# A change to a kernel

A Trainium2 kernel in raw Bass. Each change is traced through the code before it is run; then its result is given, and at the end why.

## The inputs

From the reference program:

~~~python
kernel_name = 'mk_gps_d1_gnn_r32_a7fd4b'
~~~

The reference program's inputs, by name, type and shape:

~~~text
x: float32 [10000, 512]
src: int32 [10000]
dst: int32 [10000]
L0_gnn_label: int32 [1]
L0_gnn_W1_l: float32 [512, 512]
L0_gnn_W1_r: float32 [512, 512]
L0_gnn_b1: float32 [512]
L0_gnn_W2_l: float32 [512, 512]
L0_gnn_W2_r: float32 [512, 512]
L0_gnn_b2: float32 [512]
L0_mix_w_qkv: float32 [512, 1536]
L0_mix_proj_mat: float32 [8, 64, 64]
L0_mix_w_proj: float32 [512, 512]
L0_mix_b_proj: float32 [512]
L0_ffn_Wr: float32 [512, 8]
L0_ffn_br: float32 [8]
L0_ffn_W1: float32 [8, 512, 64]
L0_ffn_b1: float32 [8, 64]
L0_ffn_W2: float32 [8, 64, 512]
L0_ffn_b2: float32 [8, 512]
~~~

## The kernel

This version passes the check below. Parts that the changes do not touch are left out, as marked.

~~~python
from contextlib import ExitStack
import concourse.bass as bass
from concourse import mybir
P = 128
D = 512
KC = D // P
TG = 4
GROUP = TG * P
N = 10000
NG = 4 * -(-N // (4 * GROUP))
NP = NG * GROUP
NT = NG * TG
PAIRS = NG // 2
TRASH = NP - P
HEADS, HD = 8, 64
EXP, EH = 8, 64
SLOTS = 21
AW = 520
# ... lines 19 to 21 left out
REG = NP + 2 * P
XT = (NP + EXP * (P - 1)) // P
CH = 13
RING = 5
# ... lines 26 to 33 left out
def need(eng, sem, value):
    if not (isinstance(value, int) and value <= 0):
        eng.wait_ge(sem, value)
def active(t, lag, count):
    return not isinstance(t, int) or 0 <= t - lag < count
def turns(eng, body, tail, head=1, last=0, skip=0):
    for k in range(skip, 8 * head):
        body(k // 8, k % 8)
    with eng.Fori(head, PAIRS - last) as it:
        for k in range(8):
            body(it, k)
    for k in range(8 * last):
        body(PAIRS - last + k // 8, k % 8)
    for k in range(tail):
        body(PAIRS, k)
def group_turns(eng, body, tail, head=1, last=0):
    for b in range(2 * head):
        body(b // 2, b % 2)
    with eng.Fori(head, PAIRS - last) as it:
        for b in range(2):
            body(it, b)
    for b in range(2 * last):
        body(PAIRS - last + b // 2, b % 2)
    for b in range(tail):
        body(PAIRS + b // 2, b % 2)
# ... lines 59 to 72 stand in the diff
          wr, br, f1, fb1, f2, fb2, ident_in, tri_in, bmask_in, hmask_in, trash_in, expand_in,
          consts_in, pad_in, out):
    with ExitStack() as ctx:
        def sb(name, shape, dt=F32):
            return ctx.enter_context(nc.sbuf_tensor(name, shape, dt))
        def sem(name):
            return ctx.enter_context(nc.semaphore(name))
        def split_d(name, shape):
            return [nc.dram_tensor(f"{name}_{n}_d", shape, F32) for n in ("high", "low")]
        w1l_d, w2r_d, f2_d = (split_d(w, [P, KC * D]) for w in ("w1l", "w2r", "f2"))
        hT_d = nc.dram_tensor("hT_d", [NG, P, KC * GROUP], F32)
        q_d = nc.dram_tensor("q_d", [NG, P, KC * GROUP], F32)
        r_d = nc.dram_tensor("r_d", [NG, P, KC * GROUP], F32)
        agg1_d = nc.dram_tensor("agg1_d", [NP, AW], F32)
        agg2_d = nc.dram_tensor("agg2_d", [NP, D], F32)
        y_d = nc.dram_tensor("y_d", [NP, D], F32)
        part_d = nc.dram_tensor("part_d", [NG, P, TG * D], F32)
        b2_d = nc.dram_tensor("b2_d", [2, EXP * D], F32)
        xs_d = nc.dram_tensor("xs_d", [EXP * REG, AW], F32)
        agg1_g = agg1_d.ap().rearrange("(g p j) w -> g p (j w)", p=P, j=TG)
        agg2_g = agg2_d.ap().rearrange("(g p j) w -> g p (j w)", p=P, j=TG)
# ... lines 94 to 149 left out
        order, idn = cst[:, 824:824 + XT], cst[:, 1040:1040 + NT]
        before, allp = word("r_before", 1120, [P], F32R), word("r_all", 912, [P], F32R)
# ... lines 152 to 161 left out
        past, gone = at("x_past", 13, shape=[P, EXP - 1, XT]), at("x_gone", 13.3125, shape=[P, EXP - 1, XT])
        tabf = at("x_table_f", 13.625, shape=[P, 2, XT])
        tabE, tabS = (at(f"x_table{i}", 13.75 + 0.0625 * i, dt=I32, shape=[P, XT]) for i in range(2))
        xs, xo = at("x_rows", 5, shape=[P, 16, AW]), at("x_out", 10, shape=[P, 4, D])
        xn = at("x_xn", 2.25, shape=[P, 2, D])
        xT_, xhs = at("x_xnT", 2.75, shape=[P, 2, KC, P]), at("x_h", 3.875, shape=[P, 2, P])
        xid = at("x_id", 4, dt=I32, shape=[P, 4, 8])
# ... lines 169 to 173 left out
        G = sb("G", [P, 4, D])
        G_low = nc.alloc_sbuf_tensor_at("G_low", [P, 4, D], F32R, offset=nc.sbuf_base - 4 * D * 4)
        S = sb("S", [P, 4, P], F32R)
# ... lines 177 to 207 left out
        e_gh, e_gl = sem("edge_sources_high"), sem("edge_sources_low")
        e_mm, e_o, e_sc = sem("edge_summed"), sem("edge_sums_out"), sem("edge_scattered")
# ... lines 210 to 231 left out
        m_ph, m_ht, m_x, m_st = (pair(n) for n in ("mix_phi_in", "mix_hT_in", "mix_x_in", "mix_stored"))
# ... lines 233 to 235 left out
        m_p, m_po = sem("mix_product"), sem("mix_part")
# ... lines 237 to 244 left out
        x_in = [sem(f"x_rows_in{k}") for k in range(8)]
        x_sc = [sem(f"x_scattered{k}") for k in range(4)]
        x_xn, x_tr, x_ev = sem("x_xn"), sem("x_transposed"), sem("x_xnT")
        x_h, x_hs, x_ht = sem("x_hidden"), sem("x_hidden_bias_and_rows"), sem("x_hidden_turned")
        x_r, x_rl, x_y, x_o = sem("x_relu_high"), sem("x_relu_low"), sem("x_product"), sem("x_out")
        s_past = {}
        for e in (nc.vector, nc.gpsimd, nc.tensor):
            s_past[e.engine] = sem(f"wait_passed_{len(s_past)}")
        block = ctx.enter_context(nc.Block())
        def prepared(eng):
            eng.drain().then_inc(s_prep, 1)
            eng.wait_ge(s_prep, 5)
        def need_apart(eng, sem, value):
            need(eng, sem, value)
            if not isinstance(value, int):
                eng.sem_inc(s_past[eng.engine], 1)
        def flat(buf, b=0):
            return buf[:, b].rearrange("p c n -> p (c n)").bitcast(F32)
        def chunks(psum):
            return psum[:, :].rearrange("p (c n) -> p c n", c=KC)
        def low_half(eng, out_, full, high):
            return eng.tensor_tensor(out_, full, high.bitcast(F32), ALU.subtract)
        def kpn(w):
            return w.rearrange("(c p) n -> p c n", p=P)
        LAG = ({"gather": 2, "stats": 4, "norm": 5, "build": 5, "high": 5, "sum": 6, "scatter": 7},
# ... lines 270 to 276 stand in the diff
        def edge_steps(turn, k):
            t = 8 * turn + k
            if isinstance(t, int) and t < 32:
                return mix_edges[t]
            return [lagged(turn, k, -ahead)] if active(t, -ahead, NT + 5) else []
        def item(ph, turn, k, what):
            lag = LAG[ph][what]
            t = 8 * turn + k
            if not active(t, lag, NT):
                return None
            turn_l, kk = lagged(turn, k, lag)
            return t - lag, turn_l, kk // 4, kk % 4
        def edge_load(sp, ph, turn, b):
            g = 2 * turn + b
            need(sp, e_s, ph * NT + 4 * g - 4)
            need(sp, e_gl, ph * NT + 4 * g - 4)
            for to, of in ((esrc[:, b, :], src_g[g]), (edst[:, b, :], dst_g[g]),
                           (erow[:, b, :], dst_row[g].to_broadcast([P, GROUP]))):
                sp.dma_start(to, of).then_inc(e_in[b], 16)
        def gather(pool, ph, i, turn, b, j, table):
            if j == 0:
                need_apart(pool, e_in[b], 48 * (ph * PAIRS + turn + 1))
            need_apart(pool, e_mm, ph * NT + i - 3)
            pool.indirect_dma_start(G[:, j, :], None, table,
                                    bass.IndirectOffsetOnAxis(ap=esrc[:, b, j:j + 1], axis=0)
                                    ).then_inc(e_g[j], 16)
        def edge_gather(pool, ph, turn, k, table, skip=0):
            it = item(ph, turn, k, "gather")
            if it and not (isinstance(it[0], int) and it[0] < skip):
                gather(pool, ph, *it, table)
        def edge_scatter(pool, ph, turn, k, agg, width):
            it = item(ph, turn, k, "scatter")
            if it:
                i, _, _, j = it
                if ph == 0 and isinstance(i, int) and i == 0:
                    pool.wait_ge(s_z1, 16 * NG)
                need_apart(pool, e_o, ph * NT + i + 1)
                need_apart(pool, e_sc, 16 * (ph * NT + i))
                pool.indirect_dma_start(agg, bass.IndirectOffsetOnAxis(ap=eidx[:, j, 0:1], axis=0),
                                        O[:, j, 0:width], None, compute_op=ALU.add).then_inc(e_sc, 16)
        def edge_build(dve, ph, turn, k):
            it = item(ph, turn, k, "build")
            if not it:
                return
            i, turn1, b, j = it
            u, ug = ph * NT + i + 1, ph * NG + 2 * turn1 + b
            if j == 0:
                dve.wait_ge(e_in[b], 48 * (ph * PAIRS + turn1 + 1))
# ... lines 325 to 328 left out
            need(dve, e_mm, u - 4)
            need(dve, e_sc, 16 * (u - 4))
            row = erow[:, b, j:GROUP:TG]
            dve.scalar_tensor_tensor(Sj[:, :], row, dstf[:, b, j:j + 1], tri[:, :], ALU.is_equal,
                                     ALU.mult, accum_out=cnt[:, j:j + 1]).then_inc(e_cnt, 1)
            dve.tensor_scalar(S[:, j, :], row, dstf[:, b, j:j + 1], 0.0, ALU.is_equal, ALU.add,
# ... lines 335 to 342 left out
        def edge_pe(pe, ph, turn, k, psum):
            it = item(ph, turn, k, "sum")
            if it:
                i, _, _, j = it
                pe.wait_ge(e_s, ph * NT + i + 1)
                need(pe, e_o, ph * NT + i)
                pe.wait_ge(e_gl, ph * NT + i + 1)
                pe.matmul(psum, S[:, j, :], G_high[:, j % 2, :], start=True, stop=False)
                pe.matmul(psum, S[:, j, :], G_low[:, j, :], start=False, stop=True).then_inc(e_mm, 1)
        def edge_out(act, ph, turn, k, psum):
            it = item(ph, turn, k, "sum")
            if it:
                i, _, _, j = it
                act.wait_ge(e_mm, ph * NT + i + 1)
                need(act, e_sc, 16 * (ph * NT + i - 3))
                act.copy(O[:, j, 0:D], psum).then_inc(e_o, 1)
        def edge_high(act, ph, turn, k):
            it = item(ph, turn, k, "high")
            if it:
                i, turn1, b, j = it
# ... lines 363 to 366 left out
                need(act, e_mm, ph * NT + i - 1)
                act.copy(G_high[:, j % 2, :], G[:, j, :]).then_inc(e_gh, 1)
        def edge_low(pool, ph, turn, k):
            it = item(ph, turn, k, "high")
            if it:
                i, _, _, j = it
                pool.wait_ge(e_gh, ph * NT + i + 1)
                low_half(pool, G_low[:, j, :], G[:, j, :], G_high[:, j % 2, :]).then_inc(e_gl, 1)
# ... lines 375 to 386 left out
        def _(sp):
# ... lines 388 to 409 left out
            def nodes(turn, k):
                t, b, j = 8 * turn + k, k // 4, k % 4
                g = 2 * turn + b
                if active(t, 7, NT):
                    turn7, k7 = lagged(turn, k, 7)
                    b7, j7 = k7 // 4, k7 % 4
                    for phase, buf, done in ((q_d, qbuf, a_qphi), (r_d, rbuf, a_re)):
                        sp.wait_ge(done, t - 6)
                        sp.dma_start(phase[2 * turn7 + b7].rearrange("p (c n) -> p c n", c=KC)[:, j7, :],
                                     buf[:, 0, j7, :]).then_inc(a_qr[j7], 16)
                if active(g, 0, NG) and j == 0 and not (isinstance(g, int) and g < 2):
                    edge_load(sp, 0, turn, b)
                if active(g, -1, NG) and j == 2 and not (isinstance(g, int) and g < 1):
                    turn1, b1_ = lagged(turn, b, -1, 2)
# ... lines 424 to 429 left out
                if isinstance(t, int) and t in split_end:
# ... lines 431 to 439 left out
                if isinstance(t, int) and t == NT - 2:
# ... lines 441 to 458 left out
            sp.wait_ge(e_sc, 16 * NT)
            for b in range(2):
                sp.dma_start(bagg[:, b].rearrange("p j w -> p (j w)"), agg1_g[b]).then_inc(b_agg[b], 16)
            def hidden(turn, b):
                g = 2 * turn + b
                end = isinstance(g, int) and g == NG
                if active(g, 1, NG):
# ... lines 466 to 469 left out
                    if active(g, -1, NG):
                        hid_in(*lagged(turn, b, -1, 2))
# ... lines 472 to 479 left out
                if isinstance(g, int) and g == 2:
# ... lines 481 to 483 left out
                if isinstance(g, int) and g == 3:
                    sp.dma_start(flat(phq[0]), q_d[0]).then_inc(m_ph[0], 16)
            group_turns(sp, hidden, 1, head=2, last=1)
            for b in range(2):
                sp.wait_ge(b_yst[b], 16 * PAIRS)
# ... lines 489 to 497 left out
            def mix(turn, k):
                b, j = k // 4, k % 4
                g = 2 * turn + b
                known = isinstance(g, int)
                if active(g, 1, NG) and j == 0 and not (known and g < 3):
                    turn1, b1_ = lagged(turn, b, 1, 2)
                    sp.wait_ge(m_p, 4 * (g - 2))
                    sp.dma_start(flat(hT, b1_), hT_d[g - 1]).then_inc(m_ht[b1_], 16)
                if j == 1:
                    if active(g, 3, NG):
                        sp.wait_ge(m_po, 4 * (g - 2))
                        sp.dma_start(part_d[g - 3], flat(mx_, 1 - b)).then_inc(m_st[1 - b], 16)
                    if active(g, 1, NG) and not (known and g < 3):
                        turn1, b1_ = lagged(turn, b, 1, 2)
                        sp.wait_ge(m_st[b1_], 16 * turn1)
                        sp.dma_start(flat(mx_, b1_), x_g[g - 1]).then_inc(m_x[b1_], 16)
                if active(g, -1, NG) and j == 2 and not (known and g < 1):
                    turn1, b1_ = lagged(turn, b, -1, 2)
                    sp.wait_ge(m_qz, 4 * g)
                    sp.dma_start(flat(phq[b1_]), q_d[2 * turn1 + b1_]).then_inc(m_ph[b1_], 16)
                for turn_e, ke in edge_steps(turn, k):
                    if ke % 4 == 2:
                        turn1, b1_ = lagged(turn_e, ke // 4, -1, 2)
                        g1 = 2 * turn1 + b1_
                        if active(g1, 0, NG) and not (isinstance(g1, int) and g1 < 2):
                            edge_load(sp, 1, turn1, b1_)
                if known and g == 3 and j == 3:
                    sp.wait_ge(s_craw, 16 * 3)
                    for to, of in ((wrs[:, :, :], kpn(wr)), (brc[0:EXP, :], br),
                                   (b1s[:, :, :].rearrange("p e h -> p (e h)"), fb1.to_broadcast([P, EXP * EH]))):
                        sp.dma_start(to, of).then_inc(s_craw, 16)
                if known and g == 5 and j == 3:
                    sp.wait_ge(s_b2, 3)
                    for n in range(2):
                        sp.dma_start(b2_d.ap()[n:n + 1].rearrange("a (e n) -> (a e) n", e=EXP),
                                     b2s[LOW * n:LOW * n + EXP, :].bitcast(F32)).then_inc(s_craw, 16)
                if known and g == 6 and j == 3:
                    sp.wait_ge(s_craw, 16 * 8)
                    for n in range(2):
                        sp.dma_start(W2b[HD + n:HD + n + 1, :, :].rearrange("p e n -> p (e n)").bitcast(F32),
                                     b2_d.ap()[n:n + 1]).then_inc(s_f, 16)
                        w2_in(W2b, 0, n, f2_d[1])
            turns(sp, mix, 5, head=4, last=1)
            def part_in(g, k):
                sp.dma_start(rp[k][:, :, :].rearrange("p j n -> p (j n)"), part_d[g]).then_inc(r_in[k], 16)
            def agg_in(g, k):
                sp.dma_start(ra[k][:, :, :].rearrange("p j n -> p (j n)"), agg2_g[g]).then_inc(r_in[k], 16)
# ... lines 545 to 562 stand in the diff
                    sp.wait_ge(r_x2, 13 * (g - 3) - 2)
                    part_in(g, k)
                    agg_in(g, k)
                if g == 17:
                    sp.dma_start(pad[:, :], pad_in).then_inc(r_pad, 16)
                    sp.dma_start(W1x[:, 0:EXP * KC * EH], f1).then_inc(s_f, 16)
                if g == 16:
                    for twice in range(2):
                        for odd in range(2):
                            w2_in(W2a, twice, odd, f2_d[0])
            group_steps(route, 0)
            sp.wait_ge(r_pad, 16)
            sp.wait_ge(r_tb, 1)
            for e in range(EXP):
                end = sp.value_load(runi[0:1, e:e + 1], min_val=0, max_val=EXP * REG - P)
                sp.dma_start(xs_d[bass.ds(end, P), :], pad[:, :]).then_inc(r_pad, 16)
            for k in range(RING):
# ... lines 580 to 592 stand in the diff
        def _(pool):
            pool.memset(zs[:, :].bitcast(F32), 0.0)
            pool.memset(E[:, :, :].bitcast(F32), 0.0)
            pool.memset(zero[:, :], 0.0).then_inc(s_zero, 1)
            pool.memset(O[:, :, :], 0.0)
            pool.memset(nhalf[:, :], -0.5)
            pool.memset(mv[:, :, :], 1.0)
            pool.memset(ones[:, :], 1.0)
            pool.memset(acc[:, :], 0.0)
            for j in range(TG):
                gather(pool, 0, j, 0, 0, j, x)
            prepared(pool)
            def split(i, q):
                high, lo, full = split_parts(i, q)
                pool.wait_ge(s_hi, 4 * i + q + 1)
                low_half(pool, lo, full, high).then_inc(s_split, 1)
            def nodes(turn, k):
                t = 8 * turn + k
                slot = 2 * (k % 2)
                if active(t, 0, NT + 4):
                    need_apart(pool, a_s2, t + 1)
# ... lines 614 to 619 left out
                if active(t, 2, NT):
                    turn2, k2 = lagged(turn, k, 2)
# ... lines 622 to 625 left out
                if active(t, 4, NT):
                    rows = 128 if not (isinstance(t, int) and t - 4 >= NT - TG) else (N - (NP - GROUP)) // TG
# ... lines 628 to 633 left out
                if isinstance(t, int) and t in quarter:
                    split(*quarter[t])
            turns(pool, nodes, 7, head=5)
            pool.wait_ge(e_sc, 16 * NT)
            for b in range(2):
                pool.wait_ge(b_yst[b], 16 * PAIRS)
            pool.wait_ge(s_z2, 16 * NG)
            def mix(turn, k):
                t = 8 * turn + k
                for te in edge_steps(turn, k):
                    edge_low(pool, 1, *te)
                    edge_gather(pool, 1, *te, y_d.ap())
                    edge_scatter(pool, 1, *te, agg2_d.ap(), D)
            turns(pool, mix, 8, head=4, last=1)
            pool.wait_ge(e_sc, 16 * 2 * NT)
            def route(g):
                k, k3 = g % RING, (g - 3) % RING
                if active(g, 3, NG):
                    pool.wait_ge(r_ch, CH * (g - 2))
                    for j in range(TG):
                        pool.indirect_dma_start(xs_d.ap(), bass.IndirectOffsetOnAxis(ap=place[:, k3, j, 0:1], axis=0),
                                                rows[:, k3, j, :], None).then_inc(r_sc[k3], 16)
                if active(g, 0, NG):
                    pool.wait_ge(r_x2, 13 * (g + 1))
                    pool.tensor_scalar(veps[:, :], rows[:, k, :, D + 1], EPS, None, ALU.add)
                    pool.tensor_scalar(rows[:, k, :, D + 2], rows[:, k, :, D], -1.0, None, ALU.mult).then_inc(r_v, 1)
                    pool.wait_ge(r_v, 3 * g + 1)
                    pool.tensor_tensor(rows[:, k, :, D + 1], veps[:, :], nhalf[:, :], ALU.pow).then_inc(r_v, 1)
                    pool.wait_ge(r_v, 3 * g + 2)
# ... lines 663 to 676 stand in the diff
                act.wait_ge(k_pe, i + 1)
                act.copy((Wk if i < KC else Wq)[0][:, 0, i % KC, :], bank[i][:, :]).then_inc(k_hi, 1)
            act.wait_ge(s_w, 16 * (len(consts) + 2))
            act.wait_ge(s_zero, 1)
            for o in (0, LOW):
                act.copy(E[o:o + HEADS, :, :].rearrange("e c p -> e (c p)"), low[o:o + HEADS, 0, :])
            prepared(act)
            def nodes(turn, k):
                t, b, j = 8 * turn + k, k // 4, k % 4
                if active(t, 4, NT):
                    act.wait_ge(a_phi, t - 3)
                    need(act, a_T, t - 5)
                    act.copy(aph[0][:, k % 2, :], low[:, k % 4, :]).then_inc(a_ph, 1)
                if active(t, 2, NT):
                    turn2, k2 = lagged(turn, k, 2)
                    act.wait_ge(a_xn, t - 1)
                    need(act, a_T, t - 5)
                    act.copy(axr[0][:, 0, k2 % 4, :], ax[:, k2 // 4, k2 % 4, :]).then_inc(a_xh, 1)
                if active(t, 6, NT):
                    turn6, k6 = lagged(turn, k, 6)
                    qr = qbuf[:, 0, k6 % 4, :]
# ... lines 698 to 712 left out
                if active(t, 2, NT):
                    turn2, k2 = lagged(turn, k, 2)
# ... lines 715 to 722 left out
                if active(t, 6, NT):
                    turn6, k6 = lagged(turn, k, 6)
# ... lines 725 to 727 left out
                if isinstance(t, int) and t in quarter:
# ... lines 729 to 753 left out
            def hidden(turn, b):
# ... lines 755 to 761 left out
                if active(g, 1, NG):
                    turn1, b1_ = lagged(turn, b, 1, 2)
# ... lines 764 to 777 left out
            def mix(turn, k):
# ... lines 779 to 787 left out
                if active(t, 3, NT):
                    turn3, kk = lagged(turn, k, 3)
                    act.wait_ge(m_qz, t - 2)
                    need(act, m_p, 4 * (2 * turn3 + kk // 4 - 1))
                    act.copy(mqz[0][:, kk // 4, kk % 4, :], low[:, kk % 4, :]).then_inc(m_qh, 1)
                if active(t, 4, NT):
                    turn4, kk = lagged(turn, k, 4)
                    if kk % 4 == 0:
                        act.wait_ge(m_ht[kk // 4], 16 * (turn4 + 1))
# ... lines 797 to 802 left out
                if isinstance(t, int) and t == 16:
# ... lines 804 to 806 left out
            act.wait_ge(b_yst[1], 16 * (PAIRS - 1))
            for j, steps in enumerate(((0, 1), (2, 3), (4,), ())):
                y_out(PAIRS - 1, 1, j)
# ... lines 810 to 812 left out
            def route(g):
# ... lines 814 to 821 left out
                                   ).then_inc(r_xn, 1)
                def turned(j):
                    i = 4 * (g - 1) + j
                    act.wait_ge(r_tr, i + 1)
                    need(act, r_l, i - 1)
                    act.copy(rxT[:, j % 2, :, :], chunks(bank[j % 2])).then_inc(r_ev, 1)
                if active(g, 1, NG):
                    normal(0)
                    normal(1)
                    turned(0)
                if active(g, 2, NG):
                    act.wait_ge(r_ch, CH * (g - 2) + 2)
                    act.activation(te[:, :], td[:, :], ACT.Exp).then_inc(r_e, 1)
                if active(g, 1, NG):
                    normal(2)
                    turned(1)
                    normal(3)
                    turned(2)
                    turned(3)
                    act.wait_ge(r_l, 4 * g)
                    need(act, r_l2, g - 2)
# ... lines 843 to 850 stand in the diff
                    act.copy(xT_[:, b, :, :], chunks(bank[b])).then_inc(x_ev, 1)
                if active(s, 6, XT):
                    act.wait_ge(x_ht, s - 5)
                    need(act, x_y, s - 7)
# ... lines 855 to 865 stand in the diff
            for i in range(2 * KC):
                dve.wait_ge(k_hi, i + 1)
                w = Wk if i < KC else Wq
                low_half(dve, w[1][:, 0, i % KC, :], bank[i][:, :], w[0][:, 0, i % KC, :]).then_inc(k_lo, 1)
            dve.wait_ge(s_w, 16 * (len(consts) + 2))
            dve.tensor_tensor(bias[:, :], bias[:, :], low[:, 1, :], ALU.add)
            prepared(dve)
            def nodes(turn, k):
                t, b, j = 8 * turn + k, k // 4, k % 4
                slot = 2 * (k % 2)
                edge = item(0, turn, k, "stats")
                if active(t, 0, NT + 4):
                    need(dve, a_s2, t)
                if active(t, 0, NT):
                    if j == 0:
                        dve.wait_ge(a_x[b], 16 * (turn + 1))
                    dve.bn_stats(st[:, :], ax[:, b, j, :]).then_inc(a_s1, 1)
                if edge:
                    i, turn4, b4, j4 = edge
                    dve.wait_ge(e_g[j4], 16 * (2 * turn4 + b4 + 1))
                    dve.bn_stats(est[:, :], G[:, j4, :]).then_inc(e_st, 1)
                need(dve, a_s3, t - 1)
                if active(t, 0, NT):
                    need_apart(dve, a_s1, t + 1)
                    last = dve.bn_aggr(mv[:, slot, :], st[:, :])
                if edge:
                    need_apart(dve, e_st, t - 3)
# ... lines 893 to 900 left out
                if active(t, 1, NT):
                    turn1, k1 = lagged(turn, k, 1)
# ... lines 903 to 922 left out
                if active(t, 2, NT):
                    turn2, k2 = lagged(turn, k, 2)
# ... lines 925 to 951 left out
            def mean(turn, b):
# ... lines 953 to 959 left out
                dve.tensor_copy(rdeg[:, bass.ds(4 * g, TG)], rd[:, b, :])
# ... lines 961 to 963 left out
            def hidden(turn, b):
                g = 2 * turn + b
                if isinstance(g, int) and g == 0:
# ... lines 967 to 972 left out
                if active(g, -1, NG):
                    mean(*lagged(turn, b, -1, 2))
# ... lines 975 to 989 left out
            def mix(turn, k):
# ... lines 991 to 995 left out
                if active(t, 3, NT):
                    turn3, kk = lagged(turn, k, 3)
# ... lines 998 to 1002 left out
                if active(t, 9, NT):
                    turn9, kk = lagged(turn, k, 9)
# ... lines 1005 to 1007 left out
                    dve.wait_ge(m_p, t - 8)
                    dve.tensor_tensor(xr, bank[4 + kk % 2][:, :], xr, ALU.add).then_inc(m_po, 1)
                if active(t, 4, NT):
                    turn4, kk = lagged(turn, k, 4)
# ... lines 1012 to 1022 left out
                if isinstance(t, int) and t == 17:
# ... lines 1024 to 1034 left out
            def each(row):
                return row[:, None, :].to_broadcast([P, TG, EXP])
            def route(g):
                k, k3 = g % RING, (g - 3) % RING
                n = CH * (g - 2)
                def x2(j):
                    if not active(g, 0, NG):
                        return
                    i = 13 * g + 3 * j + 1
                    row = rows[:, k, j, 0:D]
                    if j == 0:
                        dve.tensor_copy(rd[:, g % 2, :], rdeg[:, bass.ds(4 * g, TG)]).then_inc(r_x2, 1)
                        need(dve, r_sc[k], 64 * (g // RING))
                        dve.wait_ge(r_in[g % 4], 32 * (g // 4 + 1))
                        dve.wait_ge(r_x2, 13 * g + 1)
                    dve.scalar_tensor_tensor(row, ra[g % 4][:, j, :], rd[:, g % 2, j:j + 1], rp[g % 4][:, j, :],
                                             ALU.mult, ALU.add).then_inc(r_x2, 1)
                    dve.wait_ge(r_x2, i + 1)
                    dve.bn_stats(st[:, :], row).then_inc(r_x2, 1)
                    dve.wait_ge(r_x2, i + 2)
                    dve.bn_aggr(rows[:, k, j, D:D + 2], st[:, :]).then_inc(r_x2, 1)
# ... lines 1056 to 1065 left out
                    dve.tensor_reduce(m2[:, :], sc[:, :, :], axis=mybir.AxisListType.X, op=ALU.max).then_inc(r_ch, 1)
                    dve.wait_ge(r_ch, n + 5)
                    dve.tensor_tensor(onehot[:, :, :], over(m2), each(rev), ALU.is_equal).then_inc(r_ch, 1)
                def places():
                    n = CH * (g - 3)
                    dve.tensor_copy(rows[:, k3, :, D + 4], idn[:, bass.ds(4 * (g - 3), TG)])
                    dve.wait_ge(r_rk, g - 2)
                    dve.tensor_tensor(pos[:, :, :], bank[6][:, 0:TG * EXP].rearrange("p (j e) -> p j e", j=TG),
                                      each(run), ALU.add).then_inc(r_ch, 1)
                    dve.wait_ge(r_e, g - 2)
                    dve.reciprocal(rt[:, :], te[:, :]).then_inc(r_ch, 1)
                    dve.wait_ge(r_ch, n + 7)
                    dve.tensor_tensor(pos[:, :, :], pos[:, :, :], onehot[:, :, :].bitcast(F32), ALU.mult
                                      ).then_inc(r_ch, 1)
                    dve.wait_ge(r_ch, n + 8)
                    dve.tensor_tensor(rows[:, k3, :, D + 3], te[:, :], rt[:, :], ALU.mult).then_inc(r_ch, 1)
                    dve.wait_ge(r_ch, n + 9)
                    dve.tensor_reduce(pf[:, :], pos[:, :, :], axis=mybir.AxisListType.X, op=ALU.add).then_inc(r_ch, 1)
                    dve.tensor_tensor(run[:, :], run[:, :], bank[6][:, 64:64 + EXP], ALU.add).then_inc(r_ch, 1)
                    dve.wait_ge(r_ch, n + 11)
                    dve.tensor_copy(place[:, k3, :, 0], pf[:, :]).then_inc(r_ch, 1)
# ... lines 1087 to 1095 stand in the diff
                    best()
                x2(3)
            group_steps(route, 3)
            def made(n, ins):
                ins.then_inc(r_tb, 1)
                dve.wait_ge(r_tb, n)
            one = slice(0, 1)
            dve.wait_ge(r_ch, CH * NG)
            made(1, dve.tensor_copy(runi[one, :], run[one, :]))
            made(2, dve.scalar_tensor_tensor(cn[one, :], run[one, :], P - 1.0, first[one, :], ALU.add, ALU.subtract))
            made(3, dve.tensor_scalar(nt[one, :], cn[one, :], 7, None, ALU.arith_shift_right))
            made(4, dve.tensor_copy(ntf[one, :], nt[one, :]))
            made(5, dve.tensor_copy(until[one, 0:1], ntf[one, 0:1]))
            for e in range(1, EXP - 1):
                made(5 + e, dve.tensor_tensor(until[one, e:e + 1], until[one, e - 1:e], ntf[one, e:e + 1], ALU.add))
            made(12, dve.tensor_scalar(jump[one, :], ntf[one, :], -float(P), float(REG), ALU.mult, ALU.add))
            wide = [1, EXP - 1, XT]
            made(13, dve.tensor_tensor(past[one, :, :], order[one, None, :].to_broadcast(wide),
                                       until[one, 0:EXP - 1, None].to_broadcast(wide), ALU.is_ge))
            made(14, dve.tensor_tensor(gone[one, :, :], past[one, :, :],
                                       jump[one, 0:EXP - 1, None].to_broadcast(wide), ALU.mult))
            made(15, dve.tensor_reduce(tabf[one, 0, :], past[one, :, :].rearrange("p e u -> p u e"),
                                       axis=mybir.AxisListType.X, op=ALU.add))
            made(16, dve.tensor_reduce(tabf[one, 1, :], gone[one, :, :].rearrange("p e u -> p u e"),
                                       axis=mybir.AxisListType.X, op=ALU.add))
            made(17, dve.scalar_tensor_tensor(tabf[one, 1, :], order[one, :], float(P), tabf[one, 1, :],
                                              ALU.mult, ALU.add))
# ... lines 1123 to 1143 stand in the diff
                                      bank[2 + b][:, None, 0:EH].to_broadcast([P, 2, EH]),
                                      b1s[:, bass.ds(e, 1), :].to_broadcast([P, 2, EH]), ALU.add).then_inc(x_hs, 1)
                if active(s, 6, XT):
                    dve.wait_ge(x_r, s - 5)
# ... lines 1148 to 1154 stand in the diff
            for i in range(2 * KC):
                w = wkTs if i < KC else wqTs
                for c in range(KC):
                    last = pe.matmul(bank[i][:, c * P:(c + 1) * P], w[:, 0, c, (i % KC) * P:(i % KC + 1) * P],
                                     blockP[:, c, :], start=True, stop=True)
                last.then_inc(k_pe, 1)
            prepared(pe)
            pe.wait_ge(s_w, 16 * (len(consts) + 2))
            THREE = ((0, 0), (0, 1), (1, 0))
            def product(out_, lhs, rhs, start=True, stop=True, fourth=None):
                for c in range(KC):
                    if c == KC - 1 and fourth:
                        pe.wait_ge(*fourth)
                    for i, (l, r) in enumerate(THREE):
                        last = pe.matmul(out_, lhs(l, c), rhs(r, c), start=start and c == 0 and i == 0,
                                         stop=stop and c == KC - 1 and i == 2)
                return last
            def turn_tile(psum, row):
                for c in range(KC):
                    last = pe.transpose(psum[:, c * P:(c + 1) * P], row[:, c * P:(c + 1) * P], ident[:, :])
                return last
            def nodes(turn, k):
                t = 8 * turn + k
                if active(t, 6, NT):
                    turn6, k6 = lagged(turn, k, 6)
# ... lines 1180 to 1186 left out
                if item(0, turn, k, "sum"):
                    need(pe, a_tl, t - 2 if not isinstance(t, int) else min(t - 2, NT))
                edge_pe(pe, 0, turn, k, bank[5][:, :])
                if active(t, 3, NT):
                    turn3, k3 = lagged(turn, k, 3)
                    b3, j3 = k3 // 4, k3 % 4
# ... lines 1193 to 1196 left out
                if active(t, 2, NT):
                    turn2, k2 = lagged(turn, k, 2)
# ... lines 1199 to 1202 left out
                if active(t, 6, NT):
                    if isinstance(t, int) and t == 6:
# ... lines 1205 to 1208 left out
                if active(t, 5, NT):
# ... lines 1210 to 1212 left out
                    first = isinstance(t, int) and t == 5
                    final = isinstance(t, int) and t == NT + 4
# ... lines 1215 to 1250 left out
            def hidden(turn, b):
# ... lines 1252 to 1261 left out
                if active(g, 0, NG):
                    if isinstance(g, int) and g == 0:
# ... lines 1264 to 1279 left out
            def spread(turn, k):
                t = 8 * turn + k
                if active(t, 2, NT):
                    turn2, k2 = lagged(turn, k, 2)
# ... lines 1284 to 1302 left out
            def mix(turn, k):
                t, b, j = 8 * turn + k, k // 4, k % 4
                late = isinstance(t, int) and t == 8
# ... lines 1306 to 1311 left out
                if active(t, 8, NT):
                    turn8, kk = lagged(turn, k, 8)
# ... lines 1314 to 1321 left out
                    product(pp, lambda n, c: mqz[n][:, b8, c, cols], lambda n, c: M[n][:, 0, c, :],
                            start=False).then_inc(m_p, 1)
# ... lines 1324 to 1358 left out
                    for j in range(1, TG):
                        pe.matmul(bank[6][:, EXP * j:TG * EXP], allp[:, :], chosen[:, 0:EXP * (TG - j)],
                                  start=False, stop=j == TG - 1)
                    for j in range(TG):
                        last = pe.matmul(bank[6][:, 64:64 + EXP], allp[:, :], onehot[:, j, :],
                                         start=j == 0, stop=j == TG - 1)
                    last.then_inc(r_rk, 1)
                if active(g, 2, NG):
                    turn_logits()
                if active(g, 1, NG):
                    turn_row(0)
                    turn_row(1)
                    logits(0)
                    turn_row(2)
                    logits(1)
                if active(g, 2, NG):
                    rank()
                if active(g, 1, NG):
                    turn_row(3)
                    logits(2)
                    logits(3)
# ... lines 1380 to 1390 stand in the diff
                              W2a[:, bass.ds(e, 1), :].rearrange("p a n -> p (a n)"), start=True, stop=False)
                    pe.matmul(bank[7 - b][:, :], xh[0:HD + 2, 1 - b, 1, :],
# ... lines 1393 to 1400 stand in the diff
                        last = pe.matmul(bank[3 - b][:, 0:P], xT_[:, 1 - b, c, :],
                                         W1x[:, bass.ds(e * (KC * EH) + c * EH, P)], start=c == 0, stop=c == KC - 1)
                    last.then_inc(x_h, 1)
                if active(s, 5, XT):
                    pe.wait_ge(x_hs, s - 4)
                    need(pe, x_rl, s - 6)
                    pe.transpose(bank[5 - b][:, 0:P], xhs[:, 1 - b, :], ident[:, :]).then_inc(x_ht, 1)
                if active(s, 1, XT):
# ... lines 1409 to 1415 stand in the diff
    import numpy as np
    import concourse.bacc as bacc
    from concourse.bass_utils import run_bass_kernel_spmd
    def lay(a):
        return np.ascontiguousarray(a)
    p = np.arange(P)
    xp = np.zeros((NP, D), np.float32)
    xp[:N] = x
    srcp = np.zeros(NP, np.int32)
    srcp[:N] = src
    dstp = (TRASH + np.arange(NP) // TG % P).astype(np.int32)
    dstp[:N] = dst
    qkv = np.asarray(L0_mix_w_qkv)
    assert NP - N <= GROUP and N % TG == 0
    consts = np.zeros((P, CW), np.float32)
    consts[:, 0:P] = p[:, None] < p[None, :]
    consts[:, P:2 * P] = 1.0
    consts[:, 296:304] = EXP - np.arange(EXP)
    consts[:, 304:312] = np.arange(EXP) * REG
    consts[:, 824:824 + XT] = np.arange(XT)
# ... lines 1436 to 1468 left out
    out = nc.dram_tensor("out", (NP + XT * P, D), F32, kind="ExternalOutput").ap()
# ... lines 1470 to 1472 left out
~~~

## The check

Each version is built for the chip and then run in the instruction-level simulator with its race detector on. The run must end, and the outputs must be finite and agree with the reference within bounds. A version can fail by a data race, a semaphore race, a deadlock, NaN or inf, wrong values, a read of memory that it has not written, or a refusal by the build. The simulator fills memory that was never written with NaN and refuses most reads of bytes that still belong to an earlier tile.

## Change 1, to the kernel above

~~~diff
--- before.py
+++ after.py
@@ -59,14 +59,9 @@
 def group_steps(body, tail):
     for g in range(NG + tail):
         body(g)
-def tile_turns(eng, body, tail):
-    for k in range(16):
-        body(0, k)
-    with eng.Fori(1, XT // 16) as it:
-        for k in range(16):
-            body(it, k)
-    for k in range(XT % 16 + tail):
-        body(XT // 16 + k // 16, k % 16)
+def tile_steps(body, tail):
+    for s in range(XT + tail):
+        body(s)
 def lagged(turn, k, lag, per=8):
     return turn + (k - lag) // per, (k - lag) % per
 def build(nc, x, src, dst, w1lT, w1rT, b1, w2lT, w2rT, b2, wqT, wkT, wv, pmat, wproj, bproj,
@@ -270,7 +265,7 @@
                {"gather": 0, "build": 2, "high": 2, "sum": 3, "scatter": 4})
         mix_edges, done = [], 0
         for t in range(32):
-            now = 0 if t < 6 else 1 + (t in (12, 20, 28))
+            now = 0 if t < 6 else 1 + (t in (10, 14, 18, 22, 26, 30))
             mix_edges.append([(s // 8, s % 8) for s in range(done, done + now)])
             done += now
         ahead = done - 32
@@ -545,18 +540,21 @@
             sp.wait_ge(m_st[0], 16 * (PAIRS - 1))
             sp.wait_ge(m_qz, NT)
             part_in(0, 0)
+            sp.wait_ge(e_mm, 2 * NT)
+            part_in(1, 1)
+            sp.wait_ge(e_sc, 16 * 2 * NT)
+            agg_in(0, 0)
             mix(PAIRS, 5)
+            sp.wait_ge(m_p, NT - TG)
+            agg_in(1, 1)
             mix(PAIRS + 1, 1)
             sp.wait_ge(m_p, NT)
+            agg_in(2, 2)
+            agg_in(3, 3)
             part_in(3, 3)
-            sp.wait_ge(e_gl, 2 * NT)
-            sp.wait_ge(m_st[0], 16 * PAIRS)
-            part_in(1, 1)
             sp.wait_ge(m_st[1], 16 * PAIRS)
             part_in(2, 2)
-            sp.wait_ge(e_sc, 16 * 2 * NT)
-            for k in range(4):
-                agg_in(k, k)
+            sp.wait_ge(m_st[0], 16 * PAIRS)
             def route(g):
                 k = g % 4
                 if g >= 4:
@@ -580,13 +578,11 @@
                 sp.wait_ge(r_sc[k], 16 * NT // RING)
             sp.wait_ge(r_pad, 16 * (EXP + 1))
             sp.wait_ge(r_tb, TB)
-            def expert(turn, k):
-                s = 16 * turn + k
-                if active(s, 0, XT):
-                    need(sp, x_xn, s - 5)
-                    row = sp.value_load(tabS[0:1, bass.ds(s, 1)], min_val=0, max_val=EXP * REG - P)
-                    sp.dma_start(xs[:, k, :], xs_d[bass.ds(row, P), :]).then_inc(x_in[k % 8], 16)
-            tile_turns(sp, expert, 0)
+            def expert(s):
+                need(sp, x_xn, s - 5)
+                row = sp.value_load(tabS[0:1, s:s + 1], min_val=0, max_val=EXP * REG - P)
+                sp.dma_start(xs[:, s % 16, :], xs_d[bass.ds(row, P), :]).then_inc(x_in[s % 8], 16)
+            tile_steps(expert, 0)
             for k in range(4):
                 sp.wait_ge(x_sc[k], 16 * -(-(XT - k) // 4))
         @block.gpsimd
@@ -663,14 +659,13 @@
                     pool.tensor_tensor(rows[:, k, :, D + 2], rows[:, k, :, D + 2], rows[:, k, :, D + 1], ALU.mult
                                        ).then_inc(r_v, 1)
             group_steps(route, 3)
-            def expert(turn, k):
-                s = 16 * turn + k
+            def expert(s):
                 if active(s, 9, XT):
-                    i4 = (k - 9) % 4
-                    need_apart(pool, x_o, s - 8)
+                    i4 = (s - 9) % 4
+                    pool.wait_ge(x_o, s - 8)
                     pool.indirect_dma_start(out, bass.IndirectOffsetOnAxis(ap=xid[:, i4, 0:1], axis=0),
                                             xo[:, i4, :], None).then_inc(x_sc[i4], 16)
-            tile_turns(pool, expert, 9)
+            tile_steps(expert, 9)
         @block.scalar
         def _(act):
             for i in range(2 * KC):
@@ -843,8 +838,8 @@
                     act.activation(lgT[0:EXP, 1 - k, :], bank[3 - k][0:EXP, :], ACT.Identity,
                                    bias=brc[0:EXP, 0:1]).then_inc(r_lt, 1)
             group_steps(route, 2)
-            def expert(turn, k):
-                s, b = 16 * turn + k, k % 2
+            def expert(s):
+                k, b = s % 16, s % 2
                 if active(s, 2, XT):
                     act.wait_ge(x_tr, s - 1)
                     need(act, x_h, s - 3)
@@ -855,11 +850,11 @@
                     act.activation(xh[:, b, 0, :], bank[4 + b][:, 0:P], ACT.Relu)
                     act.activation(xh[0:EH, b, 1, :], bank[4 + b][0:EH, 0:P], ACT.Relu).then_inc(x_r, 1)
                 if active(s, 0, XT):
-                    act.wait_ge(x_in[k % 8], 16 * (2 * turn + k // 8 + 1))
+                    act.wait_ge(x_in[s % 8], 16 * (s // 8 + 1))
                     need(act, x_tr, s - 1)
                     act.activation(xn[:, b, :], xs[:, k, 0:D], ACT.Identity, bias=xs[:, k, D + 2:D + 3],
                                    scale=xs[:, k, D + 1:D + 2]).then_inc(x_xn, 1)
-            tile_turns(act, expert, 6)
+            tile_steps(expert, 6)
         @block.vector
         def _(dve):
             dve.memset(blockP[:, :, :], 0.0).then_inc(s_z, 1)
@@ -1087,9 +1082,9 @@
                 if g == 2:
                     dve.wait_ge(m_st[0], 16 * PAIRS)
                     dve.memset(rows[:, 4:RING, :, D:AW], 0.0)
+                x2(0)
                 if active(g, 3, NG):
                     places()
-                x2(0)
                 x2(1)
                 x2(2)
                 if active(g, 2, NG):
@@ -1123,21 +1118,23 @@
             made(18, dve.tensor_copy(tabE[one, :], tabf[one, 0, :]))
             dve.tensor_copy(W1x[:, EXP * KC * EH:], cst[:, 0:EH])
             made(19, dve.tensor_scalar(tabS[one, :], tabf[one, 1, :], run[one, EXP - 1:EXP], None, ALU.min))
-            def expert(turn, k):
-                s, b = 16 * turn + k, k % 2
+            expert_of = {}
+            def next_expert(u):
+                if 0 <= u < XT:
+                    expert_of[u] = dve.value_load(tabE[0:1, u:u + 1], min_val=0, max_val=EXP - 1)
+            def expert(s):
+                k, b = s % 16, s % 2
+                k8 = (s - 8) % 16
                 if active(s, 8, XT):
-                    turn8, k8 = lagged(turn, k, 8, 16)
                     dve.wait_ge(x_y, s - 7)
-                    if not (isinstance(s, int) and s < 12):
-                        turn12, k12 = lagged(turn, k, 12, 16)
-                        dve.wait_ge(x_sc[k % 4], 16 * (4 * turn12 + k12 // 4 + 1))
-                    dve.scalar_tensor_tensor(xid[:, k % 4, 0:1], order[:, bass.ds(16 * turn8 + k8, 1)],
+                    if s >= 12:
+                        dve.wait_ge(x_sc[k % 4], 16 * ((s - 12) // 4 + 1))
+                    dve.scalar_tensor_tensor(xid[:, k % 4, 0:1], order[:, s - 8:s - 7],
                                              xs[:, k8, D + 5:D + 6], xs[:, k8, D + 4:D + 5], ALU.mult, ALU.add)
                     dve.scalar_tensor_tensor(xo[:, k % 4, :], bank[6 + b][:, :], xs[:, k8, D + 3:D + 4],
                                              xs[:, k8, 0:D], ALU.mult, ALU.add).then_inc(x_o, 1)
                 if active(s, 4, XT):
-                    turn4, k4 = lagged(turn, k, 4, 16)
-                    e = dve.value_load(tabE[0:1, bass.ds(16 * turn4 + k4, 1)], min_val=0, max_val=EXP - 1)
+                    e = expert_of[s - 4]
                     dve.wait_ge(x_h, s - 3)
                     need(dve, x_ht, s - 5)
                     dve.tensor_tensor(xhs[:, b, :].rearrange("p (a h) -> p a h", a=2),
@@ -1148,7 +1145,8 @@
                     low = xh[EH:P, b, 0, :]
                     dve.scalar_tensor_tensor(low, bank[4 + b][EH:P, 0:P], 0.0, low.bitcast(F32), ALU.max,
                                              ALU.subtract).then_inc(x_rl, 1)
-            tile_turns(dve, expert, 8)
+                next_expert(s - 3)
+            tile_steps(expert, 8)
         @block.tensor
         def _(pe):
             pe.wait_ge(s_wk, 16 * (2 + HEADS))
@@ -1380,11 +1378,14 @@
             group_steps(route, 2)
             pe.wait_ge(r_tb, TB)
             pe.wait_ge(s_f, 16 * 9)
-            def expert(turn, k):
-                s, b = 16 * turn + k, k % 2
+            expert_of = {}
+            def next_expert(u):
+                if 0 <= u < XT:
+                    expert_of[u] = pe.value_load(tabE[0:1, u:u + 1], min_val=0, max_val=EXP - 1)
+            def expert(s):
+                b = s % 2
                 if active(s, 7, XT):
-                    turn7, k7 = lagged(turn, k, 7, 16)
-                    e = pe.value_load(tabE[0:1, bass.ds(16 * turn7 + k7, 1)], min_val=0, max_val=EXP - 1)
+                    e = expert_of[s - 7]
                     pe.wait_ge(x_rl, s - 6)
                     need(pe, x_o, s - 8)
                     pe.matmul(bank[7 - b][:, :], xh[:, 1 - b, 0, :],
@@ -1393,8 +1394,7 @@
                               W2b[0:HD + 2, bass.ds(e, 1), :].rearrange("p a n -> p (a n)"), start=False, stop=True
                               ).then_inc(x_y, 1)
                 if active(s, 3, XT):
-                    turn3, k3 = lagged(turn, k, 3, 16)
-                    e = pe.value_load(tabE[0:1, bass.ds(16 * turn3 + k3, 1)], min_val=0, max_val=EXP - 1)
+                    e = expert_of[s - 3]
                     pe.wait_ge(x_ev, s - 2)
                     need(pe, x_hs, s - 4)
                     for c in range(KC):
@@ -1409,7 +1409,8 @@
                     pe.wait_ge(x_xn, s)
                     need(pe, x_ev, s - 2)
                     turn_tile(bank[1 - b], xn[:, 1 - b, :]).then_inc(x_tr, 1)
-            tile_turns(pe, expert, 8)
+                next_expert(s - 2)
+            tile_steps(expert, 8)
 def kernel(x, src, dst, L0_gnn_label, L0_gnn_W1_l, L0_gnn_W1_r, L0_gnn_b1, L0_gnn_W2_l, L0_gnn_W2_r,
            L0_gnn_b2, L0_mix_w_qkv, L0_mix_proj_mat, L0_mix_w_proj, L0_mix_b_proj, L0_ffn_Wr, L0_ffn_br,
            L0_ffn_W1, L0_ffn_b1, L0_ffn_W2, L0_ffn_b2):
~~~

### Trace

1. Hunks, in order.
   - `tile_turns` becomes `tile_steps`: a fully unrolled loop over `s`.
   - `mix_edges`: double steps at t = 10, 14, 18, 22, 26, 30 instead of 12, 20, 28. Touches every phase 1 edge semaphore.
   - SP preamble of the route: order of `part_in`/`agg_in` on `rp`, `ra`, `r_in`, and their waits.
   - SP, Pool, ACT, DVE and PE `expert`: static `s`; `xs`, `xo`, `xid`, `x_in`, `x_sc`; `tabE` and `tabS` loads, and `expert_of` holding loaded values.
   - DVE `route`: `x2(0)` moves before `places()`.

2. Constants. NG = 4·ceil(10000/2048) = 20, NT = 80, PAIRS = 10, NP = 10240. XT = (10240 + 8·127)//128 = 87.

3. Edge schedule count. t = 6..31 gives 26 steps plus 6 extras, so `done` = 32 and `ahead` = 0 (before: 29 and -3). Steps: t=6..9 take 0..3, t=10 takes 4,5, t=14 takes 9,10, t=18 takes 14,15, t=30 takes 29,30, t=31 takes 31. At t=32 `lagged(turn, k, 0)` gives step 32, with no gap and no repeat. `active(t, 0, 85)` reaches step 84; the last scatter, lag 4, is item 79 at step 83. Pool's tail runs to t=87 and SP's loop to t=84. ACT's, DVE's and PE's tails are left out, but their last edge steps only move 3 earlier, so an unchanged tail still covers them.

4. Do doubled steps deadlock? For steps s-1 and s in one t:
   - Pool's gather of item s needs `e_mm` for item s-4, which PE sums at step s-1. PE needs `e_gl` for s-4, which Pool subtracts at step s-2.
   - Pool's scatter of s-4 needs ACT's `e_o` from step s-1.
   - PE's sum of s-3 needs `e_s` and `e_gl` from step s-1.
   - DVE's build of s-2 needs `e_mm` through s-6.
   
   Every need goes to an earlier step, or to PE feeding ACT or ACT feeding Pool in the same step, as at the former doubles. The PE and ACT mix lines around the edge calls are partly left out; the edge calls keep their places in the body.

5. SP in a doubled step. At t=14, s=10, `edge_load` for group 3 waits `e_s >= 80+8`, covering items 0..7. DVE builds item 7 at step 9, also in t=14. Does DVE or its feeders need something SP issues after that point? SP's hT load at t=12, x load at t=13 and phq load at t=14 precede `edge_steps` in its body. Of SP's issues in t=12 to t=15, only the `s_craw` loads of t=15 follow. In steady state step 34 waits for builds of step 33. The cycle does not form. The same waits keep `esrc`, `edst` and `erow` from being overwritten while read.

6. SP preamble: can the earlier `e_mm >= 160` and `e_sc >= 2560` hang? SP now waits for them before `mix(PAIRS, 5)`, which stores `part_d[18]`, and `mix(PAIRS+1, 1)`, which stores `part_d[19]`. PE reaches the last sum at t=82 and Pool the last scatter at t=83. Their last input from SP is the hT load of group 19 (t=80), issued, like its x load (t=81) and the store of `part_d[17]` (t=81), in SP's five tail steps. `m_st[0] >= 160` is waited for by SP itself after both mix calls and by DVE at route g=2. No engine needs it for edges. No hang.

7. `part_in(1, 1)` now waits `e_mm >= 2*NT` rather than `e_gl >= 2*NT` and `m_st[0] >= 160`. The DRAM source `part_d[1]` was stored from `mx_[1]` at g=4; later reuse of `mx_[1]` waited on its store, so it has landed. Where is `rp[1]`? Lines 152 to 161 and 169 to 173 are left out. The old `e_gl` wait points to the G area; `G_low` is placed at `nc.sbuf_base - 4 * D * 4`, on the bytes of G itself. PE is then its last reader, and `e_mm` at 160 covers PE, and through PE's `e_gl` wait also Pool and, through `e_gh`, ACT. The new wait is at least as strong for those bytes.

8. Was the dropped `m_st[0] >= 160` protecting `rp[1]` from the store out of `mx_[0]`? DVE's `dve.wait_ge(m_st[0], 16 * PAIRS)` before the memset of `rows[:, 4:RING, ...]` ties `mx_[0]` to the end of `rows`, a different live tile from `rp[1]`. `part_in(2, 2)` keeps its `m_st[1]` wait. The printed lines give no overlap of `rp[1]` with `mx_[0]`, though the addresses themselves are unseen.

9. `agg_in` calls. All four follow `e_sc >= 2560`, so `agg2_d` is complete; the Trainium skill's DMA page makes the full completion count the ordering between dependent DMAs, and that is waited for. `ra[1]` follows `m_p >= 76`, `ra[2]` and `ra[3]` follow `m_p >= 80`: graded waits matching mix buffers of groups 18 and 19. `ra[0]` follows `m_qz >= 80` and `e_mm`. Their offsets are left out. Each `r_in[k]` still receives exactly two increments of 16 before DVE's wait for 32.

10. Does earlier `agg_in(0, 0)` let DVE write `rows[0]` too soon? `r_in[0]` formerly implied `m_p` and both `m_st`. DVE's own last mix item waits `m_p >= 80` before `m_po`, so it still knows the products are finished. `rows[4]` waits `m_st[0]` at g=2, now a needed wait and still present. `x2` of g=4 follows SP's route(4), which comes after both `m_st` waits.

11. `x2(0)` before `places()`. For g, `x2(0)` writes `rows[g%5]`, `rd[g%2]` and `st`; `places` writes `rows[(g-3)%5]`, `pos`, `rt`, `pf`, `run`, `place`. They are disjoint. `x2(0)` waits `r_sc[k]` for the scatter of g-5, whose `places` ran in route(g-2), and `r_in`, whose SP wait is `13*(g-3)-2`, met in route(g-4). Neither depends on `places(g-3)`. At g=3 it waits the preamble loads; at g>=20 it returns. `r_ch` and `r_x2` increments keep their own orders.

12. Unrolled expert counts.
   - `x_in[s % 8]` at `16 * (s // 8 + 1)` equals the old value: s=20 gives index 4, count 48.
   - `x_sc[k % 4]` at s=12 is 16 and at s=94 is 16·21, for item 82 in slot 2 (2,6,...,82 are 21 items).
   - `xid` and `xo` slot s%4 equals Pool's (s'-9)%4 with s' = s+1.
   - `order[:, s - 8:s - 7]` is read only for s >= 8.
   - Tails 6, 8, 8, 9 complete lags 6, 8, 7, 9 for item 86.

   `need_apart` with an int only waits, so replacing it loses nothing: s=9 waits 1.

13. `xs` reuse: load s overwrites item s-16 after `x_xn >= s-5`. ACT's item s-6 needs the transpose of s-7, issued by PE at step s-6 after its lag 7 matmul waited `x_o >= s-14`. Item s-16 is finished.

14. `expert_of`. PE loads u at the end of step u+2 and uses it at u+3 and u+7; DVE loads at u+3 and uses at u+4. u=0 and u=86 both fall within range. `tabE` is complete: PE waits `r_tb >= TB`, DVE passed `made(18)`. About five values stay live on PE. The old code already emitted 39 bodies with two PE loads each, so many loads as such are not new. No printed limit is reached by the live set.

15. Weighing. No printed line gives a fault. The riskiest new accesses are the early `part_in(1, 1)` and `agg_in` writes onto reused SBUF; `sp.wait_ge(e_mm, 2 * NT)` closes the G bytes, while the unseen offsets of `ra` leave a residual chance of a data race. The forecast is a pass.

Verdict before the run: it passes the check (chance of passing: 80 in 100).

### Result

The version passed the check. It also gave the right result on a Trainium2 chip.

## Why change 1 passed

A near version failed with a data race:

~~~text
RaceCondition: Single-core race (core 0)
WRITE(G) without proper synchronization with prior op READ(G_low_151) which is PE instruction #8686, but this WRITE is only synchronized with PE instructions through #8684. The current op is SDMA packets on HWDGE queue of SP (qSPDynamicHW) engines 0,1,2,3,4,5,6,7,8,9,10,11,12,13,14,15 (#548 on engine 0).
Prior Instruction I-20742 :  PE Matmult out=[dt.float32@bank7_set:[[512, 128], [1, 512]]] in=[dt.float32r@G_low_151_set+1024:[[2048, 128], [1, 512]], dt.float32r@S_set+256:[[512, 128], [1, 128]]] start_tensor_calc=False stop_tensor_calc=True tile_size=(128, 128) tile_position=(0, 0)  update:S[edge_summed]++1
[cut]
~~~

From that version to this one:

~~~diff
--- before.py
+++ after.py
@@ -541,5 +541,5 @@
             sp.wait_ge(m_qz, NT)
             part_in(0, 0)
-            sp.wait_ge(e_gl, 2 * NT)
+            sp.wait_ge(e_mm, 2 * NT)
             part_in(1, 1)
             sp.wait_ge(e_sc, 16 * 2 * NT)
~~~

The risky place is SP's `part_in(1, 1)`: it writes, by DMA, SBUF bytes that phase 1 of the edge work used. The near version's message names those bytes as `G`. It says the write was not ordered after the PE read of `G_low`, in a matmul that updates `edge_summed`.

`G_low` is placed over `G` by `offset=nc.sbuf_base - 4 * D * 4`. Pool writes it in `edge_low` and counts `e_gl`; PE reads it afterwards, in `pe.matmul(psum, S[:, j, :], G_low[:, j, :], start=False, stop=True).then_inc(e_mm, 1)`. So `e_gl` at `2 * NT` says that the last low half was written, not that PE has read it. The near version waited only for that.

Here `sp.wait_ge(e_mm, 2 * NT)` stands directly before `part_in(1, 1)`. The increment rides on the last reading matmul, and the PSUM page states that engine-attached updates fire on completion. That decides the case; the code supplies the chain `e_gh`, `e_gl`, `e_mm` covering ACT, Pool and PE.

The kernel before the change had the weaker `e_gl` wait too, but SP had passed `sp.wait_ge(m_p, NT)` before it reached that load. PE's product of item 79, with lag 8, falls at t=87, and the last edge sum then fell at t=85 (step 82 with `ahead` at -3), so that wait likely covered the last edge matmul; PE's edge calls in `mix` are left out.

The trace in hindsight. The forecast was right. Step 7 decided it: PE is the last reader of `G_low`, and `e_mm` at 160 covers it. The near version's message confirms that `part_in(1, 1)` lands on `G`, which step 7 only inferred from the old `e_gl` wait.

Step 13 is one off: `need(act, x_tr, s - 1)` at item s-6 covers transposes only through item s-8, which PE issues at step s-7 after waiting `x_o >= s-15`. That still means item s-16 is finished, so the conclusion holds.

Step 14 is false in "39 bodies with two PE loads each": the old code emitted 47 PE bodies, of which 35 had both loads, 78 loads in all. Nothing follows from it.

Steps 7 and 8 compared the new wait only with `e_gl` and `m_st[0]`, and missed that `sp.wait_ge(m_p, NT)`, which likely ordered the G bytes before, now comes after `part_in(1, 1)`. Steps 3, 4, 8 and 9 rested partly on left-out lines; the pass settles their doubts, and the register count of step 14, for the simulator, and the chip run gave the right result.

To carry over. When a change drops a wait in front of a DMA that reuses SBUF, or moves the DMA ahead of one, check that the remaining wait counts the last reader's completion (here PE's `e_mm`), not the last writer's (`e_gl`).
